# A change to a kernel

A Trainium2 kernel in raw Bass. Each change is traced through the code before it is run; then its result is given, and at the end why.

## The inputs

From the reference program:

~~~python
kernel_name = 'mk_prb_d2_jaxref_r8_79d5a0'
~~~

The reference program's inputs, by name, type and shape:

~~~text
L0_attn_hidden_states: float32 [1, 1024, 512]
L0_attn_Wq: float32 [512, 512]
L0_attn_Wkv: float32 [512, 32]
L0_attn_Wo: float32 [512, 512]
L0_ffn_qweight: int32 [8, 512, 16]
L0_ffn_lut4: float32 [512, 16]
L0_ffn_lut8: float32 [512, 256]
L0_ffn_bias: float32 [512]
L1_attn_wq: float32 [4096, 512]
L1_attn_wk: float32 [1024, 512]
L1_attn_wv: float32 [1024, 512]
L1_attn_wo: float32 [512, 4096]
L1_ffn_gate_w: float32 [1376, 512]
L1_ffn_up_w: float32 [1376, 512]
L1_ffn_down_w: float32 [512, 1376]
L1_ffn_gate_a: float32 [16, 512]
L1_ffn_gate_b: float32 [1376, 16]
L1_ffn_up_a: float32 [16, 512]
L1_ffn_up_b: float32 [1376, 16]
L1_ffn_down_a: float32 [16, 1376]
L1_ffn_down_b: float32 [512, 16]
~~~

## The kernel

This version passes the check below. Parts that the changes do not touch are left out, as marked.

~~~python
from contextlib import ExitStack
import concourse.bass as bass
from concourse import mybir
ALU = mybir.AluOpType
ACT = mybir.ActivationFunctionType
AX = mybir.AxisListType
F32 = mybir.dt.float32
F32R = mybir.dt.float32r
BF16 = mybir.dt.bfloat16
I32 = mybir.dt.int32
P = 128
S, D = 1024, 512
ST, DT, BLK = S // P, D // P, 512
NB = S // BLK
# ... lines 15 to 20 left out
KPARTS = (0, 0, 1, 1, 2, 2, 0)
# ... lines 22 to 24 left out
CUT = D * (D // P) // HG0
EST_T = 64.0
H1, KV1, HD1 = 32, 8, 128
G1 = H1 // KV1
FH, RANK = 1376, 16
# ... lines 30 to 35 stand in the diff
    def inc(self, ins, by=1):
        ins.then_inc(self.sem, by)
        self.n += by
        return self.n
def products(pe, out, left, right, first, last):
    (lh, ll), (rh, rl) = left, right
    pe.matmul(out, lh, rh, start=first, stop=False)
    pe.matmul(out, lh, rl, start=False, stop=False)
    return pe.matmul(out, ll, rh, start=False, stop=last)
def build(nc, a):
    ctx = ExitStack()
    with ctx:
        def sb(name, shape, dt):
            return ctx.enter_context(nc.sbuf_tensor(name, shape, dt))
        keep = {
            "resid": sb("resid", [P, ST, D], F32),
            "xth": sb("xth", [P, DT, S], F32R),
            "xtl": sb("xtl", [P, DT, S], F32R),
            "identf": sb("identf", [P, P], F32),
            "identb": sb("identb", [P, P], BF16),
            "masku": sb("masku", [P, P], BF16),
            "stats": sb("stats", [P, ST, 6], F32),
# ... lines 58 to 64 stand in the diff
    def __init__(self, nc, ctx, keep, name, xn, bank):
        def sb(n, shape, dt=F32):
            return ctx.enter_context(nc.sbuf_tensor(name + n, shape, dt))
        def sem(n):
            return ctx.enter_context(nc.semaphore(name + n))
        self.x, self.xn, self.bank = keep["resid"], xn, bank
        self.xth, self.xtl, self.identf = keep["xth"], keep["xtl"], keep["identf"]
        self.stats, self.mv = keep["stats"], sb("mv", [P, ST, 2])
        self.veps, self.sd, self.r = sb("veps", [P, ST]), sb("sd", [P, ST]), sb("r", [P, ST])
        self.t, self.rstd = sb("t", [P, ST]), self.r
        self.step = sem("norm_step")
# ... lines 76 to 78 left out
    def vector(self, nc, dve, arrived, meanwhile=lambda: None):
        step = Count(self.step)
# ... lines 81 to 84 left out
        for st in range(ST):
            if arrived:
                dve.wait_ge(self.step, st + 1)
            n = step.inc(nc.vector.bn_aggr(self.mv[:, st, :], self.stats[:, st, :]))
        dve.wait_ge(self.step, n)
        nc.vector.tensor_scalar(self.veps[:], self.mv[:, :, 1], EPS, None, ALU.add).then_inc(self.veps_ready, 1)
# ... lines 91 to 93 left out
        dve.wait_ge(self.step, n)
        n = step.inc(nc.vector.tensor_tensor(self.t[:], self.r[:], self.r[:], ALU.mult))
        dve.wait_ge(self.step, n)
        n = step.inc(nc.vector.tensor_tensor(self.t[:], self.t[:], self.veps[:], ALU.mult))
        dve.wait_ge(self.step, n)
        n = step.inc(nc.vector.tensor_scalar(self.t[:], self.t[:], -0.5, 1.5, ALU.mult, ALU.add))
        dve.wait_ge(self.step, n)
        n = step.inc(nc.vector.tensor_tensor(self.rstd[:], self.r[:], self.t[:], ALU.mult))
        dve.wait_ge(self.step, n)
        def low(st):
            dve.wait_ge(self.turned, st + 1)
            dve.wait_ge(self.high_ready, st + 1)
            nc.vector.tensor_tensor(self.xtl[:, :, st * P:(st + 1) * P], self.bank(st).rearrange("p (c s) -> p c s", c=DT),
                                    self.xth[:, :, st * P:(st + 1) * P].bitcast(F32), ALU.subtract).then_inc(self.low_ready, 1)
# ... lines 108 to 132 left out
    for i, step in enumerate(main):
# ... lines 134 to 138 left out
def layer0(nc, a, keep):
    ctx = ExitStack()
    with ctx:
        def sb(name, shape, dt=F32):
            return ctx.enter_context(nc.sbuf_tensor(name, shape, dt))
        def sem(name):
            return ctx.enter_context(nc.semaphore(name))
        resid, xth, xtl = keep["resid"], keep["xth"], keep["xtl"]
        identf, identb, masku = keep["identf"], keep["identb"], keep["masku"]
        ps = ctx.enter_context(nc.psum_tensor("ps0", [P, 8, 512], F32))
# ... lines 149 to 161 left out
        wl = sb("wl", [P, DT, D])
# ... lines 163 to 182 left out
        with ExitStack() as late:
            def sbl(name, shape, dt=F32):
                return late.enter_context(nc.sbuf_tensor(name, shape, dt))
# ... lines 186 to 209 left out
        bit_step, idx_step, hot_made, wl_step, waited = (sem(n) for n in ("bit_step", "idx_step", "hot_made", "wl_step", "waited0"))
# ... lines 211 to 226 left out
        ACCB, TURNB = 6, 7
# ... lines 228 to 291 left out
        def _(pe):
# ... lines 293 to 341 left out
            def m_scores(t, h, j):
                pe.wait_ge(m_free, h + (t * H0 + MCREDIT + 1 - m_slots(t)))
                b0 = m_bank(t, j)
                width = (t + 1) * P
# ... lines 346 to 481 left out
        def _(act):
# ... lines 483 to 502 left out
            for b in range(NB):
                act.wait_ge(k_ps, b + 1)
                cols = slice(b * BLK, (b + 1) * BLK)
                nc.scalar.activation(vrows[96:128, cols], ps[96:128, b, :], ACT.Copy).then_inc(v_rows, 1)
                two_parts(bank(b), 1.0, b, parts_sb[0][:, 0, cols], parts_sb[1][:, 0, cols])
            def q_parts(qt):
                for n in (NB * qt, NB * qt + 1):
                    act.wait_ge(q_ps, n + 1)
                    cols = slice(n % NB * BLK, (n % NB + 1) * BLK)
# ... lines 512 to 564 left out
        def _(dve):
# ... lines 566 to 577 left out
            def parts(src, scale, n, part0, part1, part2):
                dve.wait_ge(kq_part[0], n + 1)
                if n >= 2:
                    dve.wait_ge(kq_part[2], n - 1)
                nc.vector.scalar_tensor_tensor(out=rest[:, n % 2, :], in0=src, scalar=scale, in1=part0,
                                               op0=ALU.mult, op1=ALU.subtract).then_inc(kq_rest, 1)
                dve.wait_ge(kq_rest, n + 1)
                dve.wait_ge(kq_part[1], n + 1)
                nc.vector.tensor_tensor(part2, rest[:, n % 2, :], part1, ALU.subtract).then_inc(kq_part[2], 1)
# ... lines 587 to 603 left out
            for b in range(NB):
                dve.wait_ge(k_ps, b + 1)
                cols = slice(b * BLK, (b + 1) * BLK)
# ... lines 607 to 610 left out
            for lo, hi in ((0, 32), (32, 64), (64, 96), (96, AUX)):
                part = KPARTS[lo // HD0]
# ... lines 613 to 616 left out
            def q_parts(qt):
                for n in (NB * qt, NB * qt + 1):
                    dve.wait_ge(q_ps, n + 1)
                    cols = slice(n % NB * BLK, (n % NB + 1) * BLK)
# ... lines 621 to 638 left out
            def codes(t, hg):
                n = CODES_AT[t]
                for i in range(n):
# ... lines 642 to 645 left out
                    part = slice(hg * CUT, (hg + 1) * CUT) if isinstance(hg, int) else bass.ds(hg * CUT, CUT)
# ... lines 647 to 656 left out
            def head_max(t, h, j):
                n = h + t * H0
                dve.wait_ge(m_filled, n + 1)
                width = (t + 1) * P
# ... lines 661 to 665 left out
            def split_max(t):
# ... lines 667 to 669 left out
                src = ps[0:H0, TURNB, 0:P]
# ... lines 671 to 677 left out
            def normalise(t, hg):
                u = hg + (HG0 * t - 1)
                dve.wait_ge(acc_turned, u + 1)
                src = ps[:, TURNB, 0:P].rearrange("p (h d) -> p h d", h=4)
# ... lines 682 to 738 left out
            with dve.If(some > 0):
                step = Count(rare_step)
# ... lines 741 to 783 left out
        def _(pool):
# ... lines 785 to 793 left out
            def codes(t, hg):
                n = CODES_AT[t]
                for i in range(n):
# ... lines 797 to 800 left out
                    part = slice(hg * CUT, (hg + 1) * CUT) if isinstance(hg, int) else bass.ds(hg * CUT, CUT)
# ... lines 802 to 815 left out
PT_RING, W_RING, RAW_RING = 4, 3, 2
AHEAD = 3
NPAIR, NUNIT, NHEADS = len(PAIRS), len(UNITS), 2 * len(PAIRS)
NCHUNK, NFILL = 2 + G1, NB * (2 + G1)
# ... lines 820 to 864 left out
        self.fill, self.split = {}, {}
# ... lines 866 to 873 left out
def layer1(nc, a, keep):
    ctx = ExitStack()
    with ctx:
        def sb(name, shape, dt=F32):
            return ctx.enter_context(nc.sbuf_tensor(name, shape, dt))
        def sem(name):
            return ctx.enter_context(nc.semaphore(name))
        resid, xth, xtl = keep["resid"], keep["xth"], keep["xtl"]
        identf, identb, masku = keep["identf"], keep["identb"], keep["masku"]
        ps = ctx.enter_context(nc.psum_tensor("ps1", [P, 8, 512], F32))
# ... lines 884 to 889 left out
        wh, wl = sb("wh", [P, W_RING, BLK], F32R), sb("wl1", [P, W_RING, BLK], F32R)
        woh, wol = sb("woh1", [P, G1, D], F32R), sb("wol1", [P, G1, D], F32R)
        raw = sb("raw", [P, RAW_RING, BLK])
# ... lines 893 to 895 left out
        norm = Norm(nc, ctx, keep, "l1_", None, bank)
        with ExitStack() as early:
            norm.xn = early.enter_context(nc.sbuf_tensor("xn1", [P, ST, D], F32))
        with ExitStack() as late:
            def sbl(name, shape, dt=F32):
                return late.enter_context(nc.sbuf_tensor(name, shape, dt))
# ... lines 902 to 909 stand in the diff
        proj_filled, rope_read, vt_ready = sem("proj_filled"), sem("rope_read"), sem("vt_ready")
        rotated_ready, rot_step, kq_ready = sem("rotated_ready"), sem("rot_step"), sem("kq_ready")
        qk_filled, max_step, max_ready, exp_ready, rinv_ready, p_ready = (
            sem(n) for n in ("qk_filled", "max_step", "max_ready", "exp_ready", "rinv_ready", "p_ready"))
# ... lines 914 to 920 stand in the diff
        GFILL = len(place_more.fills)
        CHUNKS = NCHUNK + G1
# ... lines 923 to 931 left out
            return ps[:, 2 * (n % 2):2 * (n % 2) + 2, :].rearrange("p b c -> p (b c)")
        def place_of(g):
# ... lines 934 to 940 stand in the diff
                    if late_step and i >= lag:
                        late_step(steps[i - lag], g)
                if late_step:
                    for s in steps[max(0, len(steps) - lag):]:
                        late_step(s, g)
# ... lines 946 to 951 stand in the diff
                return place_first.fill[s]
            return g * GFILL + (SPLIT_FIRST + place_of(g).fill[s])
        def split_count(s, g):
            if isinstance(g, int) and g < 0:
                return place_first.split[s]
            return g * SPLIT_GROUP + (SPLIT_FIRST + place_of(g).split[s])
        def free_probabilities(eng, n, g):
            j = n // 2
            if j >= 4:
                u = max(i for i, (jj, _) in enumerate(UNITS) if jj == j - 4)
                eng.wait_ge(bank_filled, fill_count(("turn", u), g) + 1)
        @block.sync
        def _(sp):
            def load(c, g, k):
                r = k % RAW_RING
                src = a["w1"][g, c] if c < NCHUNK else a["wo1"][g, c - NCHUNK]
                sp.dma_start(raw[:, r, :], src).then_inc(raw_in[r], 16)
            for c in range(NCHUNK):
# ... lines 970 to 974 left out
                if c >= RAW_RING:
                    sp.wait_ge(w_split, c - RAW_RING + 1)
                load(c, 0, c)
            def group(g, chunks):
                for k in range(chunks):
                    sp.wait_ge(w_split, g * CHUNKS + (NCHUNK + k - RAW_RING + 1))
                    if k < G1:
                        load(NCHUNK + k, g, k)
                    else:
                        load(k - G1, g + 1, k)
            with sp.Fori(0, KV1 - 1) as g:
                group(g, CHUNKS)
            group(KV1 - 1, G1)
            sp.wait_ge(rope_read, KV1 * 10)
# ... lines 989 to 1003 stand in the diff
            def proj(f, g):
                c, b = divmod(f, NB)
# ... lines 1006 to 1020 left out
                if b == 0:
                    pe.wait_ge(w_split, g * CHUNKS + (c + 1))
# ... lines 1023 to 1027 left out
            def qk(n, g):
# ... lines 1029 to 1036 left out
                pe.wait_ge(kq_ready, g * 10 + (2 * h + 4))
                q = (qth[:, h, t * P:(t + 1) * P], qtl[:, h, t * P:(t + 1) * P])
                out = qk_banks(n)
                width = (t + 1) * P
# ... lines 1041 to 1093 left out
            def step(s, g):
# ... lines 1095 to 1112 left out
        def _(act):
            norm.scalar_sqrt(nc, act)
            norm.scalar_high(nc, act)
            def step(s, g):
                kind, i = s
                if kind == "proj" and i in (2, 3):
                    gg = g + 1
                    act.wait_ge(proj_filled, gg * NFILL + (i + 1))
                    nc.scalar.activation(vt[:, i - 2, :], bank(i), ACT.Copy).then_inc(vt_ready, 1)
                elif kind in ("turn", "vturn"):
                    act.wait_ge(bank_filled, fill_count(s, g) + 1)
                    if kind == "turn":
# ... lines 1125 to 1129 left out
                        nc.scalar.activation(ptnh[:, i % PT_RING, 0:w], ps[:, b, 0:w], ACT.Copy).then_inc(high_ready, 1)
                    else:
# ... lines 1132 to 1134 left out
                        nc.scalar.activation(vh[:, 4 * i:4 * i + 4, :], bank(b).rearrange("p (t d) -> p t d", t=4),
                                             ACT.Copy).then_inc(high_ready, 1)
                elif kind == "av":
                    j, k = UNITS[i]
                    t, p = PAIRS[j]
                    if k + 2 > t:
# ... lines 1141 to 1143 left out
                        nc.scalar.activation(oth[:, ab, 2 * p:2 * p + 2, :], ps[:, 6 + j % 2, 0:2 * P].rearrange("p (h q) -> p h q", h=2),
                                             ACT.Copy).then_inc(o_high, 1)
            def late_step(s, g):
                kind, n = s
                if kind in ("qk", "qknext"):
# ... lines 1149 to 1152 left out
                    src = qk_banks(n)[:, 0:(t + 1) * P] if t else pbuf(n)
                    if t:
                        free_probabilities(act, n, gg)
                    nc.scalar.activation(pbuf(n), src, ACT.Exp, bias=negm[:, n:n + 1], accum_out=rowsum[:, n:n + 1]).then_inc(exp_ready, 1)
            walk(act, step, 2, late_step)
        @block.vector
        def _(dve):
            dve.sem_inc(y_added, 1)
# ... lines 1161 to 1167 stand in the diff
            def rope(f, g):
                gg = g + 1
# ... lines 1170 to 1172 left out
                if r >= 2 or not isinstance(gg, int):
                    dve.wait_ge(kq_ready, gg * 10 + (r - 1))
                cols = slice(f % NB * BLK, (f % NB + 1) * BLK)
                src = bank(f % 4)
# ... lines 1177 to 1179 left out
                nc.vector.scalar_tensor_tensor(out=rotb[64:128, r % 2, :], in0=src[0:64, :], scalar=c, in1=sin[0:64, cols],
                                               op0=ALU.mult, op1=ALU.mult).then_inc(rope_read, 1)
                dve.wait_ge(rope_read, gg * 10 + (r + 1))
                nc.vector.tensor_tensor(rota[:, r % 2, :], rota[:, r % 2, :], rotb[:, r % 2, :], ALU.add).then_inc(rotated_ready, 1)
            def step(s, g):
# ... lines 1185 to 1187 left out
                elif kind in ("qk", "qknext"):
# ... lines 1189 to 1193 left out
                    else:
                        free_probabilities(dve, i, gg)
                        nc.vector.tensor_tensor(pbuf(i), qk_banks(i)[:, 0:P], tscale[:], ALU.mult).then_inc(max_step, 1)
                        dve.wait_ge(max_step, gg * 4 + FIRST_TILE.index(i) + 1)
                        nc.vector.tensor_reduce(negm[:, i:i + 1], pbuf(i), AX.X, ALU.max, negate=True).then_inc(max_ready, 1)
                elif kind in ("turn", "vturn"):
                    dve.wait_ge(high_ready, split_count(s, g) + 1)
                    if kind == "turn":
# ... lines 1202 to 1204 left out
                        nc.vector.tensor_tensor(ptnl[:, i % PT_RING, 0:w], ps[:, b, 0:w], ptnh[:, i % PT_RING, 0:w].bitcast(F32),
                                                ALU.subtract).then_inc(low_ready, 1)
# ... lines 1207 to 1223 left out
            def late_step(s, g):
# ... lines 1225 to 1231 left out
        def _(pool):
            def split(src, high, low, n):
                pool.sem_inc(waited, 1)
                nc.gpsimd.tensor_scalar(high, src, 1.0, 1.0, ALU.mult, ALU.mult).then_inc(w_high, 1)
                pool.wait_ge(w_high, n)
                nc.gpsimd.tensor_tensor(low, src, high.bitcast(F32), ALU.subtract).then_inc(w_split, 1)
            def rotated(f, gg):
# ... lines 1239 to 1242 left out
                pool.wait_ge(rotated_ready, gg * 10 + (r + 1))
# ... lines 1244 to 1248 left out
                cols = slice(f % NB * BLK, (f % NB + 1) * BLK)
                if r == 0:
                    pool.sem_inc(waited, 1)
# ... lines 1252 to 1254 left out
                high, low = (kth[:, cols], ktl[:, cols]) if r < 2 else (qth[:, (r - 2) // NB, cols], qtl[:, (r - 2) // NB, cols])
                pool.sem_inc(waited, 1)
                chained(nc.gpsimd.tensor_scalar(high, sums, 1.0, 1.0, ALU.mult, ALU.mult), 4 if r == 0 else 1)
                nc.gpsimd.tensor_tensor(low, sums, high.bitcast(F32), ALU.subtract).then_inc(kq_ready, 1)
            def step(s, g):
                kind, i = s
                gg = g + 1
                if kind == "w":
                    pool.wait_ge(raw_in[i % RAW_RING], gg * (8 * CHUNKS) + 16 * (i // RAW_RING + 1))
# ... lines 1264 to 1268 left out
                elif kind == "wo":
                    k = NCHUNK + i
                    pool.wait_ge(raw_in[k % RAW_RING], g * (8 * CHUNKS) + 16 * (k // RAW_RING + 1))
                    pool.wait_ge(y_added, g * NTOK + 1)
                    split(raw[:, k % RAW_RING, :], woh[:, i, :], wol[:, i, :], g * CHUNKS + (k + 1))
                elif kind == "proj" and i not in (2, 3):
                    rotated(i, gg)
            def late_step(s, g):
                kind, n = s
                if kind in ("qk", "qknext") and n % 2 == 1:
                    gg = g + 1 if kind == "qknext" else g
                    pool.wait_ge(rinv_ready, gg * NPAIR + (n // 2 + 1))
# ... lines 1281 to 1288 stand in the diff
        name = "gate" if which == 0 else "up"
        src = a[name + "_last"] if n < P else a[name + "_main"][j]
        sp.dma_start(raw[:, k, 0:DT * n], src).then_inc(arrived, 16)
    else:
        src = a["down_main"][j] if n == P else a["down_last"]
        sp.dma_start(raw[0:n, k, :], src).then_inc(arrived, 16)
def gated(nc, a, keep):
    ctx = ExitStack()
    with ctx:
        def sb(name, shape, dt=F32):
            return ctx.enter_context(nc.sbuf_tensor(name, shape, dt))
        def sem(name):
# ... lines 1301 to 1353 stand in the diff
            sp.wait_ge(out_done, 16 * ST)
# ... lines 1355 to 1371 stand in the diff
                            pe.wait_ge(w_split, 3 * j + which + 1)
                        k = 3 * par + which
                        w3h = wh[:, k, 0:DT * n].rearrange("p (d n) -> p d n", d=DT)
# ... lines 1375 to 1542 stand in the diff
    def parts(v):
        v = np.asarray(v, np.float32)
        p0 = v.astype(bf)
        p1 = (v - p0.astype(np.float32)).astype(bf)
        return [p0, p1, (v - p0.astype(np.float32) - p1.astype(np.float32)).astype(bf)]
# ... lines 1548 to 1577 left out
def kernel(**inputs):
# ... lines 1579 to 1582 left out
    host = {k: np.asarray(v) for k, v in inputs.items()}
    laid = {
# ... lines 1585 to 1591 left out
    laid["w1"] = np.concatenate([chunks(wk, 1), chunks(wv, 1), chunks(wq, G1)], axis=1)
    laid["wo1"] = host["L1_attn_wo"].T.reshape(KV1, G1, HD1, D)
    cut = (FT - 1) * P
    for name in ("gate", "up"):
        w = host[f"L1_ffn_{name}_w"]
        laid[name + "_main"] = w[:cut].reshape(FT - 1, P, DT, P).transpose(0, 3, 2, 1).reshape(FT - 1, P, BLK)
        laid[name + "_last"] = w[cut:].reshape(FLAST, DT, P).transpose(2, 1, 0).reshape(P, DT * FLAST)
# ... lines 1599 to 1605 stand in the diff
        v = np.ascontiguousarray(v)
        arrays[f"in_{name}"] = v
        aps[name] = nc.dram_tensor(f"in_{name}", v.shape, mybir.dt.from_np(v.dtype), kind="ExternalInput").ap()
    aps["out"] = nc.dram_tensor("out_0", (S, D), F32, kind="ExternalOutput").ap()
    build(nc, aps)
    r = _run(nc, [arrays], core_ids=[0])
    return r.results[0]["out_0"].reshape(1, S, D)
~~~

## The check

Each version is built for the chip and then run in the instruction-level simulator with its race detector on. The run must end, and the outputs must be finite and agree with the reference within bounds. A version can fail by a data race, a semaphore race, a deadlock, NaN or inf, wrong values, a read of memory that it has not written, or a refusal by the build. The simulator fills memory that was never written with NaN and refuses most reads of bytes that still belong to an earlier tile.

## Change 1, to the kernel above

~~~diff
--- before.py
+++ after.py
@@ -30,6 +30,7 @@
 FT = -(-FH // P)
 FLAST = FH - (FT - 1) * P
 RS, RROWS = 32, 96
+BEGIN = 2 * P
 class Count:
     def __init__(self, sem):
         self.sem, self.n = sem, 0
@@ -58,7 +59,7 @@
         }
         layer0(nc, a, keep)
         keep["raw"] = sb("raw2", [P, 6, BLK], F32)
-        keep["araw"] = sb("araw", [P, 2 * DT + FT, RANK], F32)
+        keep["rot"] = sb("rot", [P, 3 * NB * BLK], F32)
         layer1(nc, a, keep)
         gated(nc, a, keep)
 class Norm:
@@ -902,8 +903,7 @@
             plong, pshort = sbl("plong", [P, 2, 2, S]), sbl("pshort", [P, 2, 2, BLK])
             ptnh, ptnl = sbl("ptnh", [P, PT_RING, BLK], F32R), sbl("ptnl", [P, PT_RING, BLK], F32R)
             oth, otl = sbl("oth", [P, 2, G1, P], F32R), sbl("otl", [P, 2, G1, P], F32R)
-            rota, rotb = sbl("rota", [P, 2, BLK]), sbl("rotb", [P, 2, BLK])
-            vt = sbl("vt", [P, NB, BLK])
+        rota, rotb, vt = (keep["rot"][:, i * NB * BLK:(i + 1) * NB * BLK].rearrange("p (b c) -> p b c", b=NB) for i in range(3))
         const_in = sem("c1_in")
         raw_in = [sem(f"raw_in{i}") for i in range(RAW_RING)]
         w_split, w_high = sem("w_split"), sem("w_high")
@@ -914,7 +914,7 @@
         bank_filled, high_ready, low_ready, av_unit = sem("bank_filled"), sem("bk_high"), sem("bk_low"), sem("av_unit")
         o_high, o_low, y_added = sem("o_high"), sem("o_low"), sem("y_added")
         next_in = [sem(f"next_in{i}") for i in range(3)]
-        k0_init, waited = sem("k0_init"), sem("waited")
+        k0_init, waited, low_rank_zero = sem("k0_init"), sem("waited"), sem("low_rank_zero")
         block = ctx.enter_context(nc.Block())
         first, more, final = first_steps(), group_steps(True), group_steps(False)
         place_first, place_more, place_final = Place(first), Place(more), Place(final)
@@ -934,7 +934,7 @@
             return (place_first if g < 0 else place_final) if isinstance(g, int) else place_more
         def bank_of(s, g):
             return 4 + place_of(g).fill[s] % 2
-        def walk(eng, step, lag=0, late_step=None):
+        def walk(eng, step, lag=0, late_step=None, before_last=lambda: None):
             def go(steps, g):
                 for i, s in enumerate(steps):
                     step(s, g)
@@ -946,6 +946,7 @@
             go(first, -1)
             with eng.Fori(0, KV1 - 1) as g:
                 go(more, g)
+            before_last()
             go(final, KV1 - 1)
         def fill_count(s, g):
             if isinstance(g, int) and g < 0:
@@ -989,15 +990,15 @@
             for j in range(2):
                 for which in range(3):
                     load_chunk(sp, a, keep["raw"], j, j, which, P, next_in[j])
-            araw = keep["araw"]
-            sp.dma_start(araw[:, 0:DT, :], a["gate_a"].rearrange("(c p) r -> p c r", p=P)).then_inc(next_in[2], 16)
-            sp.dma_start(araw[:, DT:2 * DT, :], a["up_a"].rearrange("(c p) r -> p c r", p=P)).then_inc(next_in[2], 16)
-            sp.wait_ge(k0_init, 3)
-            sp.dma_start(araw[:, 2 * DT:2 * DT + FT - 1, :], a["down_a"][0:(FT - 1) * P, :].rearrange("(c p) r -> p c r", p=P)).then_inc(next_in[2], 16)
-            sp.dma_start(araw[0:FLAST, 2 * DT + FT - 1, :], a["down_a"][(FT - 1) * P:FH, :]).then_inc(next_in[2], 16)
+            sp.wait_ge(low_rank_zero, 1)
+            for r in range(3):
+                rows = slice(RS * r, RS * r + RANK)
+                for which, name in enumerate(("gate", "up")):
+                    sp.dma_start(keep["rot"][rows, which * D:(which + 1) * D], a[name + "_a"]).then_inc(next_in[2], 16)
+                    sp.dma_start(keep["rot"][rows, 2 * D + which * BEGIN:2 * D + (which + 1) * BEGIN], a[name + "_b"][:, 0:BEGIN]).then_inc(next_in[2], 16)
             sp.wait_ge(next_in[0], 48)
             sp.wait_ge(next_in[1], 48)
-            sp.wait_ge(next_in[2], 64)
+            sp.wait_ge(next_in[2], 16 * 12)
         @block.tensor
         def _(pe):
             norm.tensor(nc, pe, range(EARLY))
@@ -1161,7 +1162,6 @@
             dve.sem_inc(o_low, 1)
             nc.vector.memset(k0h[:].bitcast(F32), 0.0).then_inc(k0_init, 1)
             nc.vector.memset(k0l[:].bitcast(F32), 0.0).then_inc(k0_init, 1)
-            nc.vector.memset(keep["araw"][:, 2 * DT + FT - 1, :], 0.0).then_inc(k0_init, 1)
             norm.vector(nc, dve, None)
             dve.wait_ge(norm.xn_ready, ST)
             dve.wait_ge(const_in, 64)
@@ -1281,8 +1281,12 @@
                     pool.sem_inc(waited, 1)
                     nc.gpsimd.tensor_scalar(pbuf(n - 1), pbuf(n - 1), rinv[:, n - 1:n], 1.0, ALU.mult, ALU.mult)
                     nc.gpsimd.tensor_scalar(pbuf(n), pbuf(n), rinv[:, n:n + 1], 1.0, ALU.mult, ALU.mult).then_inc(p_ready, 1)
+            def clear_low_rank():
+                pool.wait_ge(rotated_ready, KV1 * 10)
+                pool.wait_ge(kq_ready, KV1 * 10)
+                nc.gpsimd.memset(keep["rot"][0:RROWS, 0:2 * D + 2 * BEGIN], 0.0).then_inc(low_rank_zero, 1)
             pool.wait_ge(k0_init, 2)
-            walk(pool, step, 2, late_step)
+            walk(pool, step, 2, late_step, clear_low_rank)
 def load_chunk(sp, a, raw, j, par, which, n, arrived):
     k = 3 * par + which
     if which < 2:
@@ -1301,53 +1305,54 @@
             return ctx.enter_context(nc.semaphore(name))
         resid, xth, xtl = keep["resid"], keep["xth"], keep["xtl"]
         ps = ctx.enter_context(nc.psum_tensor("ps2", [P, 8, 512], F32))
-        raw, araw = keep["raw"], keep["araw"]
+        raw, low0 = keep["raw"], keep["rot"]
         wh, wl = sb("wh2", [P, 6, BLK], F32R), sb("wl2", [P, 6, BLK], F32R)
         sg, hid = sb("sg", [P, NB, BLK]), sb("hid", [P, NB, BLK])
         hidh, hidl = sb("hidh", [P, 2, S], F32R), sb("hidl", [P, 2, S], F32R)
-        asplit = sb("asplit", [P, 2, 2 * DT + FT, RROWS], F32R)
-        ah, al = asplit[:, 0, :, :], asplit[:, 1, :, :]
-        bnow, anow = sb("bnow", [RROWS, 2, 2, P], F32R), sb("anow", [P, 2, 2, RROWS], F32R)
-        BW = 2 * FH + D
-        braw, bs = sb("braw", [RROWS, BW]), sb("bs", [RROWS, BW], F32R)
-        xa = sb("xa", [RROWS, 2, S], F32R)
-        zero = sb("zero", [P, P], BF16)
-        ha = sb("ha", [RROWS, S], F32R)
+        REST = FH - BEGIN
+        LW = 2 * REST + FH + D
+        st0 = sb("st0", [RROWS, 2 * D + 2 * BEGIN], F32R)
+        lraw, st1 = sb("lraw", [RROWS, LW]), sb("st1", [RROWS, LW], F32R)
         raw_in = [sem(f"raw2_in{i}") for i in range(6)]
-        zero_ready, now_ready, waited = sem("zero_ready"), sem("now_ready"), sem("waited2")
-        b_in, b_zero = sem("b_in"), sem("b_zero")
-        a_high, a_low, b_high, b_ready = sem("a_high"), sem("a_low"), sem("b_high"), sem("b_ready")
-        xa_filled, xa_high, xa_ready = sem("xa_filled"), sem("xa_high"), sem("xa_ready")
+        waited = sem("waited2")
+        l_zero, l_in = sem("l_zero"), [sem(f"l_in{i}") for i in range(2)]
+        st0_high, st0_low, st1_high, st1_low = (sem(n) for n in ("st0_high", "st0_low", "st1_high", "st1_low"))
+        fold_filled, fold_added = sem("fold_filled"), sem("fold_added")
         w_high, w_split = sem("w2_high"), sem("w2_split")
         gu_filled, silu_done, hid_made, hid_high, hid_low = (sem(n) for n in ("gu_filled", "silu_done", "hid_made", "hid_high", "hid_low"))
-        ha_filled, ha_high, ha_ready = sem("ha_filled"), sem("ha_high"), sem("ha_ready")
         down_filled, added, out_done = sem("down_filled"), sem("added"), sem("out2_done")
         block = ctx.enter_context(nc.Block())
+        A_COLS, B_COLS = slice(0, 2 * D), slice(2 * D, 2 * D + 2 * BEGIN)
+        GU_COLS, DA_COLS, DB_COLS = slice(0, 2 * REST), slice(2 * REST, 2 * REST + FH), slice(2 * REST + FH, LW)
         def rows(j):
-            return FLAST if isinstance(j, int) and j == FT - 1 else P
-        def walk(eng, start, body):
-            start()
-            loops = (FT - 2) // 2
-            with eng.Fori(0, loops) as jj:
-                body(jj * 2, 0)
-                body(jj * 2 + 1, 1)
-            for j in range(2 * loops, FT):
-                body(j, j % 2)
+            return FLAST if j == FT - 1 else P
+        def width(j, which):
+            return DT * rows(j) if which < 2 else D
+        def parts(j):
+            return P if j < FT - 1 else FLAST
+        def tile(buf, j, which):
+            k = 3 * (j % 2) + which
+            return buf[:, k, 0:DT * rows(j)] if which < 2 else buf[0:rows(j), k, :]
+        def fold_bank(j, which):
+            f = 3 * j + which
+            if which < 2:
+                return ps[:, 6 + f % 2, 0:DT * rows(j)]
+            return ps[0:rows(j), 6 + f % 2, :]
         @block.sync
         def _(sp):
-            def load(j, par, which):
-                if not (isinstance(j, int) and j < 2):
+            sp.wait_ge(l_zero, 1)
+            for r in range(3):
+                band = slice(RS * r, RS * r + RANK)
+                sp.dma_start(lraw[band, DA_COLS], a["down_a"]).then_inc(l_in[0], 16)
+                sp.dma_start(lraw[band, DB_COLS], a["down_b"]).then_inc(l_in[0], 16)
+            for r in range(3):
+                band = slice(RS * r, RS * r + RANK)
+                for which, name in enumerate(("gate", "up")):
+                    sp.dma_start(lraw[band, which * REST:(which + 1) * REST], a[name + "_b"][:, BEGIN:FH]).then_inc(l_in[1], 16)
+            for j in range(2, FT):
+                for which in range(3):
                     sp.wait_ge(w_split, 3 * j + (which - 5))
-                load_chunk(sp, a, raw, j, par, which, rows(j), raw_in[3 * par + which])
-            sp.wait_ge(b_zero, 1)
-            for r in range(3):
-                for name, c0, n in (("gate_b", 0, FH), ("up_b", FH, FH), ("down_b", 2 * FH, D)):
-                    sp.dma_start(braw[RS * r:RS * r + RANK, c0:c0 + n], a[name]).then_inc(b_in, 16)
-            def body(j, par):
-                if not (isinstance(j, int) and j + 2 >= FT):
-                    for which in (0, 1, 2):
-                        load(j + 2, par, which)
-            walk(sp, lambda: None, body)
+                    load_chunk(sp, a, raw, j, j % 2, which, rows(j), raw_in[3 * (j % 2) + which])
             for t in range(ST):
                 sp.wait_ge(added, ST * (FT - 1) + t + 2)
                 sp.dma_start(a["out"].rearrange("(t p) d -> p t d", p=P)[:, t, :], resid[:, t, :]).then_inc(out_done, 16)
@@ -1355,17 +1360,28 @@
         @block.tensor
         def _(pe):
             pe.sem_inc(down_filled, 1)
-            pe.wait_ge(a_low, 1)
-            for g in range(2):
+            def fold(j, which):
+                f = 3 * j + which
+                if f >= 2:
+                    pe.wait_ge(fold_added, f - 1)
+                out, n = fold_bank(j, which), rows(j)
+                if which < 2:
+                    if j < 2:
+                        pe.wait_ge(st0_low, 2)
+                        b = st0[:, 2 * D + which * BEGIN + j * P:2 * D + which * BEGIN + j * P + n]
+                    else:
+                        pe.wait_ge(st1_low, 3)
+                        b = st1[:, which * REST + (j - 2) * P:which * REST + (j - 2) * P + n]
+                    for c in range(DT):
+                        last = pe.matmul(out[:, c * n:(c + 1) * n], st0[:, which * D + c * P:which * D + (c + 1) * P], b, start=True, stop=True)
+                else:
+                    pe.wait_ge(st1_low, 2)
+                    last = pe.matmul(out, st1[:, DA_COLS.start + j * P:DA_COLS.start + j * P + n], st1[:, DB_COLS], start=True, stop=True)
+                last.then_inc(fold_filled, 1)
+            def gate_up(j):
+                n, par = rows(j), j % 2
                 for b in range(NB):
-                    for d in range(DT):
-                        last = products(pe, ps[0:RROWS, 4 + 2 * g + b, :], (ah[:, g * DT + d, :], al[:, g * DT + d, :]),
-                                        (xth[:, d, b * BLK:(b + 1) * BLK], xtl[:, d, b * BLK:(b + 1) * BLK]), d == 0, d == DT - 1)
-                    last.then_inc(xa_filled, 1)
-            def gate_up(j, par):
-                n = rows(j)
-                for b in range(NB):
-                    if not (isinstance(j, int) and j == 0):
+                    if j:
                         pe.wait_ge(hid_made, j * 2 + (b - 1))
                     for which in range(2):
                         if b == 0:
@@ -1375,168 +1391,153 @@
                         w3l = wl[:, k, 0:DT * n].rearrange("p (d n) -> p d n", d=DT)
                         out = ps[0:n, 2 * b + which, :]
                         for d in range(DT):
-                            products(pe, out, (w3h[:, d, :], w3l[:, d, :]),
-                                     (xth[:, d, b * BLK:(b + 1) * BLK], xtl[:, d, b * BLK:(b + 1) * BLK]), d == 0, False)
-                        if isinstance(j, int) and j == 0:
-                            pe.wait_ge(xa_ready, 4)
-                        pe.wait_ge(now_ready, 2 * j + 2)
-                        last = pe.matmul(out, bnow[:, par, which, 0:n], xa[:, which, b * BLK:(b + 1) * BLK], start=False, stop=True)
+                            last = products(pe, out, (w3h[:, d, :], w3l[:, d, :]),
+                                            (xth[:, d, b * BLK:(b + 1) * BLK], xtl[:, d, b * BLK:(b + 1) * BLK]), d == 0, d == DT - 1)
                     last.then_inc(gu_filled, 1)
-            def hidden_a(j, par):
-                n = rows(j)
+            def down(j):
+                n, par = rows(j), j % 2
                 pe.wait_ge(hid_low, 2 * j + 2)
-                for b in range(NB):
-                    cols = slice(b * BLK, (b + 1) * BLK)
-                    l = (anow[0:n, par, 0, :], anow[0:n, par, 1, :])
-                    r = (hidh[0:n, par, cols], hidl[0:n, par, cols])
-                    start = isinstance(j, int) and j == 0
-                    lastj = isinstance(j, int) and j == FT - 1
-                    last = products(pe, ps[0:RROWS, 6 + b, :], l, r, start, lastj)
-                    if lastj:
-                        last.then_inc(ha_filled, 1)
-            def down(j, par):
-                n = rows(j)
                 pe.wait_ge(w_split, 3 * j + 3)
-                lastj = isinstance(j, int) and j == FT - 1
-                if lastj:
-                    pe.wait_ge(ha_ready, NB)
                 for t in range(ST):
-                    if not (isinstance(j, int) and j == 0 and t < 2):
+                    if not (j == 0 and t < 2):
                         pe.wait_ge(added, ST * j + max(1, t))
-                    out = ps[:, 4 + t % 2, :]
-                    last = products(pe, out, (hidh[0:n, par, t * P:(t + 1) * P], hidl[0:n, par, t * P:(t + 1) * P]),
-                                    (wh[0:n, 3 * par + 2, :], wl[0:n, 3 * par + 2, :]), True, not lastj)
-                    if lastj:
-                        last = pe.matmul(out, ha[:, t * P:(t + 1) * P], bs[:, 2 * FH:2 * FH + D], start=False, stop=True)
-                    last.then_inc(down_filled, 1)
-            def start():
-                gate_up(0, 0)
-                pe.wait_ge(zero_ready, 1)
-                for b in range(NB):
-                    pe.matmul(ps[0:RROWS, 6 + b, :], zero[:, 0:RROWS], zero[:, 0:1].to_broadcast([P, BLK]), start=True, stop=False)
-            def body(j, par):
-                if not (isinstance(j, int) and j == FT - 1):
-                    gate_up(j + 1, 1 - par)
-                hidden_a(j, par)
-                down(j, par)
-            walk(pe, start, body)
+                    products(pe, ps[:, 4 + t % 2, :], (hidh[0:n, par, t * P:(t + 1) * P], hidl[0:n, par, t * P:(t + 1) * P]),
+                             (wh[0:n, 3 * par + 2, :], wl[0:n, 3 * par + 2, :]), True, True).then_inc(down_filled, 1)
+            fold(0, 0)
+            fold(0, 1)
+            gate_up(0)
+            fold(0, 2)
+            fold(1, 0)
+            fold(1, 1)
+            fold(1, 2)
+            for j in range(FT):
+                if j + 1 < FT:
+                    gate_up(j + 1)
+                if j + 2 < FT:
+                    fold(j + 2, 0)
+                    fold(j + 2, 1)
+                down(j)
+                if j + 2 < FT:
+                    fold(j + 2, 2)
         @block.scalar
         def _(act):
-            for g in range(2):
-                for b in range(NB):
-                    act.wait_ge(xa_filled, 2 * g + b + 1)
-                    nc.scalar.activation(xa[:, g, b * BLK:(b + 1) * BLK], ps[0:RROWS, 4 + 2 * g + b, :], ACT.Copy).then_inc(xa_high, 1)
-            def low_rank(j, par):
-                n = rows(j)
-                if not (isinstance(j, int) and j < 2):
-                    act.wait_ge(down_filled, ST * j - (ST - 1))
-                cols = slice(j * P, j * P + n) if isinstance(j, int) else bass.ds(j * P, n)
-                nc.scalar.activation(bnow[:, par, :, 0:n], bs[:, 0:2 * FH].bitcast(F32).rearrange("p (w n) -> p w n", w=2)[:, :, cols],
-                                     ACT.Copy).then_inc(now_ready, 1)
-                tile = slice(2 * DT + j, 2 * DT + j + 1) if isinstance(j, int) else bass.ds(2 * DT + j, 1)
-                nc.scalar.activation(anow[:, par, :, :].unsqueeze(2), asplit[:, :, tile, :].bitcast(F32), ACT.Copy).then_inc(now_ready, 1)
-            def hidden(j, par):
-                n = rows(j)
+            nc.scalar.activation(st0[:, A_COLS], low0[0:RROWS, A_COLS], ACT.Copy).then_inc(st0_high, 1)
+            def high(j, which):
+                f = 3 * j + which
+                act.wait_ge(fold_added, f + 1)
+                if j >= 2:
+                    if which < 2:
+                        act.wait_ge(gu_filled, 2 * j - 2)
+                    else:
+                        act.wait_ge(down_filled, ST * j - (ST - 1))
+                nc.scalar.activation(tile(wh, j, which), tile(raw, j, which), ACT.Copy).then_inc(w_high, 1)
+            def hidden(j):
+                n, par = rows(j), j % 2
                 for b in range(NB):
                     act.wait_ge(gu_filled, 2 * j + (b + 1))
                     nc.scalar.activation(sg[0:n, b, :], ps[0:n, 2 * b, :], ACT.Silu).then_inc(silu_done, 1)
                 for b in range(NB):
                     act.wait_ge(hid_made, 2 * j + (b + 1))
-                    if not (isinstance(j, int) and j < 2):
+                    if j >= 2:
                         act.wait_ge(down_filled, ST * j - (ST - 1))
                     nc.scalar.activation(hidh[0:n, par, b * BLK:(b + 1) * BLK], hid[0:n, b, :], ACT.Copy).then_inc(hid_high, 1)
-            def body(j, par):
-                if not (isinstance(j, int) and j == FT - 1):
-                    low_rank(j + 1, 1 - par)
-                    hidden(j + 1, 1 - par)
-            def start():
-                act.wait_ge(b_ready, 1)
-                low_rank(0, 0)
-                hidden(0, 0)
-            walk(act, start, body)
-            for b in range(NB):
-                act.wait_ge(ha_filled, b + 1)
-                nc.scalar.activation(ha[:, b * BLK:(b + 1) * BLK], ps[0:RROWS, 6 + b, :], ACT.Copy).then_inc(ha_high, 1)
+            high(0, 0)
+            high(0, 1)
+            act.wait_ge(l_in[0], 16 * 6)
+            nc.scalar.activation(st1[:, DA_COLS], lraw[:, DA_COLS], ACT.Copy).then_inc(st1_high, 1)
+            act.wait_ge(l_in[1], 16 * 6)
+            nc.scalar.activation(st1[:, GU_COLS], lraw[:, GU_COLS], ACT.Copy).then_inc(st1_high, 1)
+            hidden(0)
+            high(0, 2)
+            for which in range(3):
+                high(1, which)
+            for j in range(FT):
+                if j + 1 < FT:
+                    hidden(j + 1)
+                if j + 2 < FT:
+                    for which in range(3):
+                        high(j + 2, which)
         @block.vector
         def _(dve):
             dve.sem_inc(added, 1)
-            def split_a(c0, c1):
-                rep = araw[:, c0:c1, :].unsqueeze(2).to_broadcast([P, c1 - c0, RROWS // RANK, RANK])
-                high, low = (part[:, c0:c1, :].rearrange("p c (k r) -> p c k r", r=RANK) for part in (ah, al))
-                nc.vector.tensor_copy(high, rep).then_inc(a_high, 1)
-                dve.wait_ge(a_high, 1 if c0 == 0 else 2)
-                nc.vector.tensor_tensor(low, rep, high.bitcast(F32), ALU.subtract).then_inc(a_low, 1)
-            split_a(0, 2 * DT)
-            nc.vector.memset(braw[:], 0.0).then_inc(b_zero, 1)
-            nc.vector.memset(zero[:], 0.0).then_inc(zero_ready, 1)
-            split_a(2 * DT, 2 * DT + FT)
-            dve.wait_ge(b_in, 16 * 9)
-            nc.vector.tensor_copy(bs[:], braw[:]).then_inc(b_high, 1)
-            dve.wait_ge(b_high, 1)
-            nc.vector.tensor_tensor(bs[RS:2 * RS, :], braw[RS:2 * RS, :], bs[RS:2 * RS, :].bitcast(F32), ALU.subtract).then_inc(b_ready, 1)
-            for g in range(2):
-                for b in range(NB):
-                    dve.wait_ge(xa_high, 2 * g + b + 1)
-                    part = xa[2 * RS:RROWS, g, b * BLK:(b + 1) * BLK]
-                    nc.vector.tensor_tensor(part, ps[2 * RS:RROWS, 4 + 2 * g + b, :], part.bitcast(F32), ALU.subtract).then_inc(xa_ready, 1)
+            nc.vector.memset(lraw[:], 0.0).then_inc(l_zero, 1)
+            nc.vector.tensor_copy(st0[:, B_COLS], low0[0:RROWS, B_COLS]).then_inc(st0_high, 1)
+            dve.wait_ge(st0_high, 2)
+            band = slice(2 * RS, RROWS)
+            nc.vector.tensor_tensor(st0[band, B_COLS], low0[band, B_COLS], st0[band, B_COLS].bitcast(F32), ALU.subtract).then_inc(st0_low, 1)
+            band = slice(RS, 2 * RS)
+            nc.vector.tensor_tensor(st0[band, A_COLS], low0[band, A_COLS], st0[band, A_COLS].bitcast(F32), ALU.subtract).then_inc(st0_low, 1)
+            def add(j, which):
+                f = 3 * j + which
+                dve.wait_ge(fold_filled, f + 1)
+                if j >= 2:
+                    dve.wait_ge(raw_in[3 * (j % 2) + which], 16 * (j // 2))
+                nc.vector.tensor_tensor(tile(raw, j, which), fold_bank(j, which), tile(raw, j, which), ALU.add).then_inc(fold_added, 1)
             def hidden(j):
                 n = rows(j)
                 for b in range(NB):
                     dve.wait_ge(silu_done, 2 * j + (b + 1))
-                    if not (isinstance(j, int) and j == 0):
+                    if j:
                         dve.wait_ge(hid_low, 2 * j + (b - 1))
                     nc.vector.tensor_tensor(hid[0:n, b, :], ps[0:n, 2 * b + 1, :], sg[0:n, b, :], ALU.mult).then_inc(hid_made, 1)
-            def body(j, par):
-                if not (isinstance(j, int) and j == FT - 1):
+            add(0, 0)
+            add(0, 1)
+            dve.wait_ge(l_in[0], 16 * 6)
+            nc.vector.tensor_copy(st1[:, DB_COLS], lraw[:, DB_COLS]).then_inc(st1_high, 1)
+            dve.wait_ge(st1_high, 2)
+            band = slice(2 * RS, RROWS)
+            nc.vector.tensor_tensor(st1[band, DB_COLS], lraw[band, DB_COLS], st1[band, DB_COLS].bitcast(F32), ALU.subtract).then_inc(st1_low, 1)
+            band = slice(RS, 2 * RS)
+            nc.vector.tensor_tensor(st1[band, DA_COLS], lraw[band, DA_COLS], st1[band, DA_COLS].bitcast(F32), ALU.subtract).then_inc(st1_low, 1)
+            add(0, 2)
+            add(1, 0)
+            add(1, 1)
+            dve.wait_ge(st1_high, 3)
+            band = slice(2 * RS, RROWS)
+            nc.vector.tensor_tensor(st1[band, GU_COLS], lraw[band, GU_COLS], st1[band, GU_COLS].bitcast(F32), ALU.subtract).then_inc(st1_low, 1)
+            hidden(0)
+            add(1, 2)
+            for j in range(FT):
+                if j + 1 < FT:
                     hidden(j + 1)
-                else:
-                    for b in range(NB):
-                        dve.wait_ge(ha_high, b + 1)
-                        part = ha[2 * RS:RROWS, b * BLK:(b + 1) * BLK]
-                        nc.vector.tensor_tensor(part, ps[2 * RS:RROWS, 6 + b, :], part.bitcast(F32), ALU.subtract).then_inc(ha_ready, 1)
+                if j + 2 < FT:
+                    add(j + 2, 0)
+                    add(j + 2, 1)
                 dve.wait_ge(added, ST * j + 1)
                 for t in range(ST):
                     dve.wait_ge(down_filled, ST * j + (t + 2))
                     nc.vector.tensor_tensor(resid[:, t, :], ps[:, 4 + t % 2, :], resid[:, t, :], ALU.add).then_inc(added, 1)
-            walk(dve, lambda: hidden(0), body)
+                if j + 2 < FT:
+                    add(j + 2, 2)
         @block.gpsimd
         def _(pool):
-            def split(j, par, which):
-                k, n = 3 * par + which, rows(j)
-                if not (isinstance(j, int) and j < 2):
-                    pool.wait_ge(raw_in[k], 8 * (j - par))
-                if not (isinstance(j, int) and j < 2):
+            def low(j, which):
+                f = 3 * j + which
+                pool.wait_ge(w_high, f + 1)
+                if j >= 2:
                     if which < 2:
                         pool.wait_ge(gu_filled, 2 * j - 2)
                     else:
                         pool.wait_ge(down_filled, ST * j - (ST - 1))
-                if which < 2:
-                    src, high, low = raw[:, k, 0:DT * n], wh[:, k, 0:DT * n], wl[:, k, 0:DT * n]
-                else:
-                    src, high, low = raw[0:n, k, :], wh[0:n, k, :], wl[0:n, k, :]
-                pool.sem_inc(waited, 1)
-                nc.gpsimd.tensor_scalar(high, src, 1.0, 1.0, ALU.mult, ALU.mult).then_inc(w_high, 1)
-                pool.wait_ge(w_high, 3 * j + which + 1)
-                nc.gpsimd.tensor_tensor(low, src, high.bitcast(F32), ALU.subtract).then_inc(w_split, 1)
-            def hidden(j, par):
-                n = rows(j)
+                nc.gpsimd.tensor_tensor(tile(wl, j, which), tile(raw, j, which), tile(wh, j, which).bitcast(F32), ALU.subtract).then_inc(w_split, 1)
+            def hidden(j):
+                n, par = rows(j), j % 2
                 for b in range(NB):
                     pool.wait_ge(hid_high, 2 * j + (b + 1))
                     cols = slice(b * BLK, (b + 1) * BLK)
                     nc.gpsimd.tensor_tensor(hidl[0:n, par, cols], hid[0:n, b, :], hidh[0:n, par, cols].bitcast(F32), ALU.subtract).then_inc(hid_low, 1)
-            def start():
-                for which in range(3):
-                    split(0, 0, which)
-                for which in range(3):
-                    split(1, 1, which)
-                hidden(0, 0)
-            def body(j, par):
-                if not (isinstance(j, int) and j == FT - 1):
-                    hidden(j + 1, 1 - par)
-                if not (isinstance(j, int) and j + 2 >= FT):
+            low(0, 0)
+            low(0, 1)
+            hidden(0)
+            low(0, 2)
+            for which in range(3):
+                low(1, which)
+            for j in range(FT):
+                if j + 1 < FT:
+                    hidden(j + 1)
+                if j + 2 < FT:
                     for which in range(3):
-                        split(j + 2, par, which)
-            walk(pool, start, body)
+                        low(j + 2, which)
 def _constants():
     import numpy as np
     bf = mybir.dt.np(BF16)
@@ -1599,7 +1600,7 @@
     down = host["L1_ffn_down_w"].T
     laid["down_main"], laid["down_last"] = down[:cut].reshape(FT - 1, P, D), down[cut:]
     for name in ("gate", "up", "down"):
-        laid[name + "_a"], laid[name + "_b"] = host[f"L1_ffn_{name}_a"].T, host[f"L1_ffn_{name}_b"].T
+        laid[name + "_a"], laid[name + "_b"] = host[f"L1_ffn_{name}_a"], host[f"L1_ffn_{name}_b"].T
     laid.update(_constants())
     arrays, aps = {}, {}
     for name, v in laid.items():
~~~

### Trace

1. Hunks in order.
- `BEGIN = 2 * P` is 256.
- `keep["araw"]` goes; `keep["rot"]` [P, 3072] F32 arrives.
- `rota, rotb, vt` become views of `rot`: columns 0:1024, 1024:2048 and 2048:3072.
- Semaphore `low_rank_zero` is new.
- `walk` in layer 1 gets `before_last`, run between the loop and `go(final, ...)`.
- SP loads twelve low-rank pieces into `rot` instead of four into `araw`.
- The third `k0_init` memset goes.
- Pool gets `clear_low_rank`.
- `gated` is rewritten: the low-rank product is folded into the raw weights through PSUM banks 6 and 7, with `st0`, `lraw`, `st1` and semaphores `l_zero`, `l_in`, `st0_high/low`, `st1_high/low`, `fold_filled/added`. All loops are unrolled.
- On the host, `_a` is no longer transposed.

2. Space. `rot` is 12 KiB, the same as the three tiles it replaces. In `gated`: resid, xth and xtl 48, raw 12, rot 12, wh and wl 24, sg and hid 8, hidh and hidl 16, st0 6, lraw and st1 about 32 KiB (LW = 2·1120 + 1376 + 512 = 4128). With the small tiles this is near 160 KiB, below the roughly 208 usable KiB. Closed.

3. Does `clear_low_rank` overwrite live data? It writes columns 0:1536, which is all of `rota` and half of `rotb`; `vt` starts at 2048. DVE's last accesses to both buffers are in the add that increments `rotated_ready`, awaited at 80. Pool's own reads end in the instruction incrementing `kq_ready`, also awaited at 80. The final group's projections run as gg = 7 in the last loop trip, in agreement with `rope_read, KV1 * 10`. Some of `rotated` is unprinted, but its last printed operation increments `kq_ready`. SP then waits `low_rank_zero` 1 before its DMAs and waits 16·12 = 192 for 3·2·2 = 12 of them. Removing the third `k0_init` increment leaves Pool's `wait_ge(k0_init, 2)` satisfiable. Closed.

4. Do the host shapes fit? The old `(c p) r` view of `.T` had D rows, so the raw `gate_a` is [16, 512], matching `rot[rows, which*D:(which+1)*D]`. `down_a` is [16, 1376], matching `DA_COLS`; `gate_b.T` is [16, 1376], cut at 256. Both destination widths agree.

5. Is the fold arithmetic right? The bands at 0, 32 and 64 hold A as high, low, high and B as high, high, low. The sum is AhBh + AlBh + AhBl. Rows 16 to 31 of each band are zero from the memsets. For gate and up, `out[:, c*n:(c+1)*n]` receives A columns c·128 onward against B columns of tile j, and `laid` transposes to [j, p, dt, n], the same layout. At j = 10, n = 96 and the slice ends at 1120 = REST. For down, out is [n, D]. Each product has its own `start=True, stop=True`, and nothing accumulates across the column pieces; clearing written-bits leaves the data. Values close.

6. Can the chain of the first tiles hang? PE runs fold(0,0), fold(0,1), gate_up(0), fold(0,2), fold(1,0), fold(1,1), fold(1,2). Fold f waits `fold_added` f−1: f = 2 waits 1, f = 5 waits 4. DVE does add(0,0), add(0,1), the DB and DA part of the st1 split, add(0,2), add(1,0), add(1,1), the GU part, hidden(0), add(1,2). ACT does high(0,0), high(0,1), two st1 copies, hidden(0), high(0,2), high(1,·). Pool does low(0,0), low(0,1), hidden(0), low(0,2), low(1,·). gate_up(0) needs `w_split` 1 and 2, which come before any wait on gate_up. hidden(0) on DVE needs Silu, and Silu needs only gate_up(0). No cycle here.

7. A middle trip, j = 0 in the loop. gate_up(1) needs `w_split` 4 and 5 and `hid_made` 1 and 2, all reachable. SP loads tile 2 after `w_split` 1, 2, 3. add(2,0) waits `raw_in` 16·1. high(2,0) waits `gu_filled` 2, so gate_up(0) has read the slot; high(2,2) waits `down_filled` 9 = 1 + 8, so down(0) has. fold(2,0), f = 6, waits `fold_added` 5. add(2,2) stands after the residual adds and fold(2,2) after down(0): consistent. At the last trip, j = 10, nothing is loaded or folded, and down(10) needs `w_split` 33 = 3·11. SP's output waits start at 8·10 + 2 = 82. No deadlock.

8. PSUM banks 6 and 7: fold f reuses the bank of f−2, and `fold_added` f−1 counts that add. Banks 4 and 5 are guarded by `added`, banks 0 to 3 by `hid_made`. Each vector op has at most one PSUM input. The split bands have both SBUF inputs starting on partition 32 or 64 together. Closed.

9. Now the shared split semaphores. `st0_high` has two increments in all, ACT's A copy and DVE's B copy, and `wait_ge(st0_high, 2)` needs both. That is sound.
`st1_high` has three:
- ACT after `l_in[0]`: `st1[:, DA_COLS]`.
- ACT after `l_in[1]`: `st1[:, GU_COLS]`.
- DVE: `nc.vector.tensor_copy(st1[:, DB_COLS], ...)`.

DVE then does `dve.wait_ge(st1_high, 2)`. Which two is that? ACT's order makes DA always one of them. The second can be DVE's own DB copy or ACT's GU copy. Does anything hold GU back until DVE has passed this wait? ACT's only wait between DA and GU is `act.wait_ge(l_in[1], 16 * 6)`, fed by SP's DMAs, which depend only on `l_zero`. Nothing from DVE after add(0,1) orders it. So value 2 can be met by {DA, DB} or {DA, GU}.

10. The consequence: the instruction behind the wait is the subtraction on `st1[64:96, DB_COLS]`, reading what the DVE copy just before it wrote. The Trainium skill's VectorE page says that the DRAIN after each op does not make a same-engine read-after-write safe and that AWS's compiler treats one as needing a semaphore. With {DA, GU} that read is not covered by the wait. In likely timing, the 512-column DVE copy ends before ACT's 1376-column copy and the values come out right, so the fault lies in the ordering, not in a number. The GU increment is also unordered with the wait itself. `wait_ge(st1_high, 3)` later needs all three and is sound, as are PE's `st1_low` waits, fed by DVE alone.

11. Other multi-source counts: `l_in[0]` and `l_in[1]` are each awaited only at their full 96. `w_high`, `w_split`, `fold_added` and `hid_*` each have one incrementing engine. `raw_in[k]` has one DMA in flight, since the reload waits for a `w_split` that follows the earlier wait.

12. Weighing: deadlock, space, shapes and values all close. The one open fault is `wait_ge(st1_high, 2)` with three increments from two unordered engines, so different increments can meet it on a legal schedule. The same-engine read in step 10 is its data-race face; the semaphore ambiguity is the root. The forecast is a semaphore race on `st1_high`.

Verdict before the run: it fails with a semaphore race (chance of passing: 10 in 100).

### Result

The version failed with a semaphore race.

~~~text
SemaphoreRace: DVE (I-14884) waits for semaphore $230 st1_high >= 2, which can be met by DVE (I-14882) (incremented it to 1), Activation (I-14671) (incremented it to 2) and also by Activation (I-14671) (incremented it to 2), Activation (I-14673) (incremented it to 3): on hardware the wait may pass after either.
~~~

## Trying a fix

Step 9 found this fault. DVE I-14884 is `dve.wait_ge(st1_high, 2)`; I-14882 is likely the DB copy, I-14671 the DA copy and I-14673 the GU copy. A semaphore for GU alone leaves `st1_high` two increments, both required. No second printed wait shows the slip.

~~~diff
--- before.py
+++ after.py
@@ -1317,5 +1317,5 @@
         waited = sem("waited2")
         l_zero, l_in = sem("l_zero"), [sem(f"l_in{i}") for i in range(2)]
-        st0_high, st0_low, st1_high, st1_low = (sem(n) for n in ("st0_high", "st0_low", "st1_high", "st1_low"))
+        st0_high, st0_low, st1_high, st1_low, gu_high = (sem(n) for n in ("st0_high", "st0_low", "st1_high", "st1_low", "st1_gu_high"))
         fold_filled, fold_added = sem("fold_filled"), sem("fold_added")
         w_high, w_split = sem("w2_high"), sem("w2_split")
@@ -1447,5 +1447,5 @@
             nc.scalar.activation(st1[:, DA_COLS], lraw[:, DA_COLS], ACT.Copy).then_inc(st1_high, 1)
             act.wait_ge(l_in[1], 16 * 6)
-            nc.scalar.activation(st1[:, GU_COLS], lraw[:, GU_COLS], ACT.Copy).then_inc(st1_high, 1)
+            nc.scalar.activation(st1[:, GU_COLS], lraw[:, GU_COLS], ACT.Copy).then_inc(gu_high, 1)
             hidden(0)
             high(0, 2)
@@ -1493,5 +1493,5 @@
             add(1, 0)
             add(1, 1)
-            dve.wait_ge(st1_high, 3)
+            dve.wait_ge(gu_high, 1)
             band = slice(2 * RS, RROWS)
             nc.vector.tensor_tensor(st1[band, GU_COLS], lraw[band, GU_COLS], st1[band, GU_COLS].bitcast(F32), ALU.subtract).then_inc(st1_low, 1)
~~~

`st1_high` reaches 2 only by the DA and DB copies, so the wait covers both. `gu_high` has one increment and one wait for 1, placed before the GU subtraction as before, so no order changes and no cycle arises. The one extra semaphore replaces none, yet `gated` still declares fewer than it did before the change. The main risk is a second fault that the first stopped the check from reaching, in the folds or the final values. Chance of passing: 86 in 100.

The patched version passed the check.

The run confirms the cure in the simulator; the patched version was not run on a chip. The wait for 2 now needs both remaining increments, and the last subtraction waits for its own copy. No overlap and no part of the change is given up. The `DB_COLS` subtraction still waits for the `DA_COLS` copy too, as in the change. A semaphore for the `DB_COLS` copy alone, with its own wait, would be another place to mend.

## Why change 1 failed

A wait for a count is sound only if the same increments must always meet it. The rule comes from the message. Before the change the low-rank split had it: `b_high` got one increment, from `nc.vector.tensor_copy(bs[:], braw[:])`, and `dve.wait_ge(b_high, 1)` could be met by nothing else.

Whether a chip is harmed was not run. If both ACT copies finish first, the wait passes without covering the `DB_COLS` copy; but that copy starts at partition 0 and the subtraction at partition 64, and by the VectorE page's model such a subtraction is held until the copy has finished.

The trace in hindsight. Step 9 decided it, with the same pair of sets that the message prints. Step 10 names the read that the wait then leaves uncovered.

Step 3 rests partly on the unprinted part of `rotated`, and says so. Step 10's claim about likely timing was an estimate, and the message agrees with its order: the DVE increment came first. That the values come out right was not shown by the failing run.

The pass of the patched version settles, for the simulator, the doubts on space, deadlock, the fold's values and the `rot` reuse, since the patch changes only which semaphore one copy increments and one wait reads.

To carry over. When increments that nothing orders reach one semaphore, as from two engines or two DMAs, list every increment that can arrive before each wait; a threshold below the total is sound only if the same increments must always be the ones that meet it.
